# A change to a kernel

A Trainium2 kernel in raw Bass. Each change is traced through the code before it is run; then its result is given, and at the end why.

## The inputs

From the reference program:

~~~python
kernel_name = 'mk_gnn_resnorm_d4_gnn_r32_54dcc8'
~~~

The reference program's inputs, by name, type and shape:

~~~text
x: float32 [3125, 128]
src: int32 [100000]
dst: int32 [100000]
edge_type_8: int32 [100000]
L0_gnn_W1: float32 [128, 128]
L0_gnn_b1: float32 [128]
L0_gnn_W2: float32 [128, 128]
L0_gnn_b2: float32 [128]
L1_gnn_weight: float32 [8, 128, 128]
L1_gnn_self_weight: float32 [128, 128]
L1_gnn_bias: float32 [128]
L2_gnn_W_self: float32 [128, 128]
L2_gnn_b_self: float32 [128]
L2_gnn_W_neigh: float32 [128, 128]
L2_gnn_b_neigh: float32 [128]
L2_gnn_W_gate: float32 [128, 256]
L2_gnn_b_gate: float32 [128]
L2_gnn_ln_gamma: float32 [128]
L2_gnn_ln_beta: float32 [128]
L3_gnn_W1: float32 [128, 512]
L3_gnn_a_src1: float32 [8, 64]
L3_gnn_a_dst1: float32 [8, 64]
L3_gnn_b1: float32 [512]
L3_gnn_W2: float32 [512, 512]
L3_gnn_a_src2: float32 [8, 64]
L3_gnn_a_dst2: float32 [8, 64]
L3_gnn_b2: float32 [512]
L3_gnn_W3: float32 [512, 128]
L3_gnn_a_src3: float32 [1, 128]
L3_gnn_a_dst3: float32 [1, 128]
L3_gnn_b3: float32 [128]
~~~

## The kernel

This version passes the check below. Parts that the changes do not touch are left out, as marked.

~~~python
from contextlib import ExitStack
import concourse.bass as bass
from concourse import mybir
F32 = mybir.dt.float32
I32 = mybir.dt.int32
F16 = mybir.dt.float16
ALU = mybir.AluOpType
ACT = mybir.ActivationFunctionType
AX = mybir.AxisListType.X
P = 128
N = 3125
E = 100000
D = 128
R = 8
HEADS, HID = 8, 64
HC = HEADS * HID
HALF = (HC + HEADS) // 2
N_LOOP = 625
WINDOWS = -(-N // P)
W = WINDOWS + WINDOWS % 2
NP = W * P
B = 4
GROUP = B * P
GROUPS = -(-E // GROUP)
V = GROUPS + WINDOWS - 1
UNROLL = 4
AHEAD = 3
TILES = -(-E // P)
T_PAD = -(-TILES // UNROLL) * UNROLL
DEG_LO = 25
DEG_HI = N // DEG_LO
CW = 16
CW_BLOCK = P // CW
C_WINDOWS = WINDOWS * CW_BLOCK
CB = 2
C_GROUPS = -(-E // (CB * P))
CV = -(-(C_GROUPS + C_WINDOWS - 1) // UNROLL) * UNROLL
C_COLS = WINDOWS * CW
RING = 8
STORE_LAG = 4
LOOP_W = -(-N_LOOP // P)
ROW = HC + 2 * HEADS
LN_EPS = 1e-5
SLOPE = 0.2
TINY = 1e-37
N_CONST = 13
assert V % UNROLL == 0 and W % 2 == 0 and DEG_HI * DEG_LO == N and CW_BLOCK == RING
PHASES = [("blocks", "plain"), ("dense", "gcn1"), ("blocks", "plain"), ("dense", "gcn2"),
          ("dense", "rel"), ("dense", "self"), ("pass", "norm"), ("blocks", "plain"), ("dense", "mix"), ("dense", "gate"),
          ("dense", "h1"), ("pass", "att8"), ("dense", "h2"), ("pass", "att8"), ("dense", "h3"), ("blocks", "att1")]
L0_SUM1, L0_SUM2, L2_SUM = (k for k, x in enumerate(PHASES) if x == ("blocks", "plain"))
N_WEIGHTS = 9 + 2 + 2 + 3 + 6 + 2 + 3
DENSE = {"gcn1": (1, D, 0), "gcn2": (1, D, 0), "rel": (1, R * D, R * D), "self": (1, D, 0), "mix": (2, D, 0),
# ... lines 54 to 68 left out
def before(phase, name):
    return sum(gained(*PHASES[k]).get(name, 0) for k in range(phase))
def gnn_kernel(nc, a, out):
    ctx = ExitStack()
    with ctx:
        def sb(name, shape, dt=F32):
            return ctx.enter_context(nc.sbuf_tensor(name, shape, dt))
        def ps(name, shape):
            return ctx.enter_context(nc.psum_tensor(name, shape, F32))
        sems = {}
        def sem(name):
            if name not in sems:
                sems[name] = ctx.enter_context(nc.semaphore(name))
            return sems[name]
        c_matrix = nc.dram_tensor("c_matrix", [WINDOWS, P, CW_BLOCK, C_COLS], F32).ap()
        degree_rows = nc.dram_tensor("degree_rows", [NP * R], F32).ap()
        rel_table = nc.dram_tensor("rel_table", [NP, R * D], F32).ap()
        att_table = [nc.dram_tensor(f"att_table{k}", [NP, ROW], F32).ap() for k in range(2)]
        target_rows = nc.dram_tensor("target_rows", [2, NP], F32).ap()
# ... lines 88 to 92 left out
        iota_visit = sb("iota_visit", [P, CV])
        iota_row = sb("iota_row", [P, C_WINDOWS])
        iota_node = sb("iota_node", [P, DEG_LO])
        iota_deg = sb("iota_deg", [P, DEG_LO * R], F16)
        iota_16 = sb("iota_16", [P, P], F16)
        iota_c = sb("iota_c", [P, C_COLS], F16)
        window_of = sb("window_of", [P, V + UNROLL], I32)
        c_window = sb("c_window", [P, CV], I32)
        c_slot = sb("c_slot", [P, CV], I32)
        c_keep = sb("c_keep", [P, CV])
        c_end = sb("c_end", [P, C_WINDOWS], I32)
        edge_row = sb("edge_row", [P, V + AHEAD, B], I32)
        edge_rel_row = sb("edge_rel_row", [P, V + AHEAD, B], I32)
# ... lines 106 to 114 left out
        ab = sb("ab", [P, W, 2 * HEADS])
        rel_degree = sb("rel_degree", [P, DEG_LO * R])
        node_degree = sb("node_degree", [P, DEG_LO])
        uf = sb("uf", [P, W, 2 * HEADS])
        tv = sb("tv", [P, W, 2 * HEADS])
# ... lines 120 to 133 left out
        rows_g = sb("rows_g", [P, 2, B, ROW])
        rows_w = sb("rows_w", [P, 2, B, HC + HEADS])
        onehot = sb("onehot", [P, UNROLL, B, P])
        onehot_t = sb("onehot_t", [P, 2, B, P])
        index_now = sb("index_now", [P, UNROLL, B], I32)
        factor = sb("factor", [P, B, 2 * HEADS])
        coef = sb("coef", [P, B])
# ... lines 141 to 146 left out
        CH, CCH = -(-GROUPS // P), -(-C_GROUPS // P)
        taken = [0]
        def scratch(cols, dt=F32):
            part = flat[:, taken[0]:taken[0] + cols]
            taken[0] += cols
            assert taken[0] <= W * (HC + HEADS)
            return part if dt is F32 else part.bitcast(dt)
# ... lines 154 to 157 left out
        select = scratch(CH * V).rearrange("p (c v) -> p c v", c=CH)
        c_select = scratch(CCH * CV).rearrange("p (c v) -> p c v", c=CCH)
        free_order = scratch(2 * T_PAD, I32).rearrange("p (k t) -> p k t", k=2)
        deg_hi, deg_lo, deg_tmp = scratch(T_PAD), scratch(T_PAD), scratch(T_PAD)
        deg_int = scratch(T_PAD, I32)
        g_flat = rows_g[:, :, :, :].rearrange("p s b c -> p (s b c)")
        w_flat = rows_w[:, :, :, :].rearrange("p s b c -> p (s b c)")
        TH = 100
        below = w_flat[:, 0:TH * DEG_LO].rearrange("p (k d) -> p k d", k=TH)
        above = sb("above", [P, C_WINDOWS])
        step_row = sb("step_row", [P, C_WINDOWS])
        step_int = sb("step_int", [P, C_WINDOWS], I32)
        step_col = sb("step_col", [P, 4])
        window_f = sb("window_f", [P, CV])
        group_f = sb("group_f", [P, CV])
        reached = w_flat[:, 0:2 * CV].rearrange("p (c v) -> p c v", c=2)
        c_lo = sb("c_lo", [P, CV + 1, CB])
        c_key = sb("c_key", [P, CV + 1, CB])
        deg_hot = w_flat[:, 0:UNROLL * DEG_LO * R // 2].bitcast(F16).rearrange("p (u c) -> p u c", u=UNROLL)
        hi_hot = g_flat[:, CW_BLOCK * C_COLS:CW_BLOCK * C_COLS + UNROLL * P // 2].bitcast(F16).rearrange("p (u c) -> p u c", u=UNROLL)
        lo_hot = onehot[:, :, :, :].rearrange("p u b c -> p (u b c)")[:, 0:UNROLL * CB * P // 2].bitcast(F16) \
            .rearrange("p (u b c) -> p u b c", u=UNROLL, b=CB)
        key_hot = w_flat[:, 0:UNROLL * CB * C_COLS // 2].bitcast(F16).rearrange("p (u b c) -> p u b c", u=UNROLL, b=CB)
        c_int = tile_t[:, :, :].rearrange("p s c -> p (s c)")[:, 0:CV].bitcast(I32).rearrange("p (k v) -> p k v", k=2)
        ring = g_flat[:, 0:RING * C_COLS].rearrange("p (k c) -> p k c", k=RING)
        cat = flat[:, 0:W * 2 * D].rearrange("p (w c) -> p w c", w=W)
        z = flat[:, W * 2 * D:W * 3 * D].rearrange("p (w c) -> p w c", w=W)
        acc = flat[:, W * 3 * D:W * (4 * D + 1)].rearrange("p (w c) -> p w c", w=W)
        spare = rows_w[:, :, :, :].rearrange("p s b c -> p (s b c)")[:, 0:W * D].rearrange("p (w c) -> p w c", w=W)
        setup_rows = g_flat
        c_block = flat[:, 0:2 * CW_BLOCK * C_COLS].rearrange("p (s d h) -> p s d h", s=2, h=WINDOWS)
        slope1 = g_flat[:, 0:CW_BLOCK * C_COLS].rearrange("p (d h) -> p d h", h=WINDOWS)
        slope2 = flat[:, W * 2 * D:W * 2 * D + CW_BLOCK * C_COLS].rearrange("p (d h) -> p d h", h=WINDOWS)
        h_one = w_flat[:, 0:W * (D + 1)].rearrange("p (w c) -> p w c", w=W)
        target_now = tile_t[:, :, 0:2 * P].rearrange("p s (k d) -> p s k d", k=2)
        att_rows = {"h1": setup_rows[:, 0:2 * HC].rearrange("p (k c) -> p k c", k=2),
                    "h2": setup_rows[:, 2 * HC:4 * HC].rearrange("p (k c) -> p k c", k=2),
                    "h3": setup_rows[:, 4 * HC:4 * HC + 2 * D].rearrange("p (k c) -> p k c", k=2)}
# ... lines 196 to 198 left out
        ps_t = ps("ps_t", [P, 2, 512])
        ps_v = ps("ps_v", [P, 2, 512])
        BIAS = {}
        for k, name in enumerate(["L0_gnn_b1", "L0_gnn_b2", "L1_gnn_bias", "L2_gnn_b_self", "L2_gnn_b_neigh",
                                  "L2_gnn_b_gate", "L2_gnn_ln_gamma", "L2_gnn_ln_beta", "L3_gnn_b3"]):
            BIAS[name] = rows[:, k * D:(k + 1) * D]
        def over_windows(row):
            return row.unsqueeze(1).to_broadcast([P, W, row.shape[-1]])
        def over_features(column, n=D):
            return column.unsqueeze(2).to_broadcast([P, column.shape[1], n])
        def gather_table(phase):
            att_before = sum(1 for k in range(phase) if PHASES[k] == ("pass", "att8"))
            kind = PHASES[phase][1]
            if kind == "norm":
                return rel_table.rearrange("n (r c) -> (n r) c", c=D), edge_rel_row, D
            return att_table[att_before], edge_row, ROW
        def lookup_values(kind):
            return (rel_norm, R) if kind == "norm" else (tv, 2 * HEADS)
        def loop_tiles(eng, head, body):
            head()
            body(0, 0, 0, False)
            body(1, 1, 0, False)
            with eng.Fori(1, W // 2 - 1) as i:
                body(i * 2, 0, i, False)
                body(i * 2 + 1, 1, i, False)
            body(W - 2, 0, W // 2 - 1, False)
            body(W - 1, 1, W // 2 - 1, True)
        def loop_blocks(eng, body):
            body(0, 0, 0)
            body(1, 1, 0)
            with eng.Fori(1, WINDOWS // 2) as i:
                body(i * 2, 0, i)
                body(i * 2 + 1, 1, i)
            body(WINDOWS - 1, 0, WINDOWS // 2)
        def later(n, at):
            return not isinstance(n, int) or n >= at
        def loop_visits(eng, head, body, tail, visits=V):
            head()
            for n in range(UNROLL):
                body(n, n)
            with eng.Fori(1, visits // UNROLL) as i:
                for k in range(UNROLL):
                    body(i * UNROLL + k, k)
            tail()
        N_TARGETS = (CW, P)
        N_EDGE_LOADS = 2 * (-(-(C_GROUPS - 1) // P) + 1) + 3 * (-(-(GROUPS - 1) // P) + 1)
        WALKS = [(C_WINDOWS, CV, C_GROUPS, CB, 2), (WINDOWS, V, GROUPS, B, 3)]
        def ordered(walk, k, b, half):
            if walk == 0:
                return (ps_sum, ps_tail, ps_t, ps_v)[2 * k + b][:, half, 0:CV // 2]
            return (ps_tail, ps_sum, ps_t)[k][:, b // 2, b % 2 * 256 + half * (V // 2):b % 2 * 256 + (half + 1) * (V // 2)]
        block = ctx.enter_context(nc.Block())
        @block.sync
        def _(sp):
            sp.wait_ge(sem("lists_cleared"), 3)
            for k, name in enumerate(["dst", "edge_type_8"]):
                whole = E // P
                sp.dma_start(free_order[:, k, 0:whole], a[name][0:whole * P].rearrange("(p t) -> p t", p=P)).then_inc(sem("free_loaded"), 16)
                sp.dma_start(free_order[0:E - whole * P, k, whole:whole + 1],
                             a[name][whole * P:E].rearrange("(p t) -> p t", t=1)).then_inc(sem("free_loaded"), 16)
            for lists, names, groups, size in ((c_raw, ("src", "dst"), C_GROUPS, CB * P), (raw, ("src", "dst", "edge_type_8"), GROUPS, GROUP)):
                for k, name in enumerate(names):
                    for g in range(0, groups - 1, P):
# ... lines 262 to 272 left out
                sp.dma_start(row, a[name].partition_broadcast(P)).then_inc(sem("weights_loaded"), 16)
# ... lines 274 to 284 left out
                    sp.dma_start(att_rows[name][:, k, :], a[f"L3_gnn_a_{side}{layer}"].rearrange("h c -> (h c)").partition_broadcast(P)).then_inc(sem("weights_loaded"), 16)
            for k in range(2):
                sp.dma_start(bias_wide[:, k, :], a[f"L3_gnn_b{k + 1}"].partition_broadcast(P)).then_inc(sem("weights_loaded"), 16)
# ... lines 288 to 293 left out
            sp.wait_ge(sem("c_walk_ready"), 1)
            for w in range(RING - STORE_LAG, RING):
                sp.sem_inc(sem(f"c_stored{w}"), 16)
            with sp.Fori(0, WINDOWS) as j:
                for w in range(CW_BLOCK):
                    end = sp.value_load(c_end[0:1, bass.ds(j * CW_BLOCK + w, 1)], min_val=1, max_val=CV)
                    sp.wait_ge(sem("c_added"), end)
                    sp.dma_start(c_matrix[bass.ds(j, 1), :, w, :].rearrange("j p c -> p (j c)"), ring[:, w, :]).then_inc(sem(f"c_stored{w}"), 16)
                    sp.wait_ge(sem(f"c_stored{(w - STORE_LAG) % RING}"), j * 16 + 16)
                    sp.sem_inc(sem("c_windows_free"), 1)
            for w in range(RING - STORE_LAG, RING):
                sp.wait_ge(sem(f"c_stored{w}"), WINDOWS * 16 + 16)
                sp.sem_inc(sem("c_windows_free"), 1)
            att = 0
            for phase, (kind, what) in enumerate(PHASES):
                if kind == "blocks":
# ... lines 310 to 315 left out
                    def load_block(j, s, turn):
                        if later(j, 2):
                            sp.wait_ge(sem("block_summed"), summed + j - 1)
                        sp.dma_start(flat[:, s * CW_BLOCK * C_COLS:(s + 1) * CW_BLOCK * C_COLS],
                                     c_matrix[bass.ds(j, 1), :, :, :].rearrange("j p w c -> p (j w c)")).then_inc(sem(f"block_loaded{s}"), 16)
                        if what == "att1":
                            for k in range(2):
                                sp.dma_start(tile_t[:, s, k * P:(k + 1) * P], target_rows[k, bass.ds(j * P, P)].partition_broadcast(P)
                                             ).then_inc(sem(f"target_loaded{s}"), 16)
                    loop_blocks(sp, load_block)
                if kind == "dense" and DENSE[what][2]:
                    cols = DENSE[what][2]
                    table = {"rel": rel_table, "h1": att_table[0], "h2": att_table[1]}[what]
                    copied, stored = before(phase, "product_copied"), before(phase, "row_stored")
                    with sp.Fori(0, W // 2) as i:
                        for s in range(2):
                            sp.wait_ge(sem("product_copied"), copied + i * 2 + s + 1)
                            sp.dma_start(table[bass.ds((i * 2 + s) * P, P), 0:cols], tile_out[:, s, 0:cols]).then_inc(sem(f"row_stored{s}"), 16)
                    for s in range(2):
                        sp.wait_ge(sem(f"row_stored{s}"), stored + W // 2 * 16)
# ... lines 336 to 347 left out
        def _(pool):
# ... lines 349 to 356 left out
            pool.iota(iota_col[:, :], pattern=[[1, P]], base=0, channel_multiplier=0,
                      allow_small_or_imprecise_dtypes=True).then_inc(sem("constants"), 1)
            pool.iota(iota_part[:, :], pattern=[[0, 1]], base=0, channel_multiplier=1,
                      allow_small_or_imprecise_dtypes=True).then_inc(sem("constants"), 1)
            pool.iota(iota_rel[:, :, :], pattern=[[0, B], [1, R]], base=0, channel_multiplier=0,
                      allow_small_or_imprecise_dtypes=True).then_inc(sem("constants"), 1)
            for tile, pattern, base, across in (
                    (iota_visit[:, :], [[1, CV]], 0, 0), (iota_row[:, :], [[1, C_WINDOWS]], 0, 0), (iota_node[:, :], [[1, DEG_LO]], 0, DEG_LO),
                    (iota_deg[:, :], [[1, DEG_LO * R]], 0, 0), (iota_c[:, :], [[1, C_COLS]], 0, 0), (iota_16[:, :], [[1, P]], 0, 0)):
                pool.iota(tile, pattern=pattern, base=base, channel_multiplier=across,
                          allow_small_or_imprecise_dtypes=True).then_inc(sem("constants"), 1)
            pool.memset(zero_row[:, :], 0.0).then_inc(sem("constants"), 1)
            pool.iota(loop_mask[:, :], pattern=[[P, LOOP_W]], base=0, channel_multiplier=1,
                      allow_small_or_imprecise_dtypes=True).then_inc(sem("constants"), 1)
            pool.memset(ones[:, :], 1.0).then_inc(sem("constants"), 1)
            passes = 0
# ... lines 373 to 381 left out
                    def slope_one(j, s, turn):
                        pool.wait_ge(sem(f"target_loaded{s}"), turn * 32 + 32)
                        if later(j, 1):
                            pool.wait_ge(sem("slopes_joined"), j)
                        pool.tensor_tensor(slope1, uf[:, 0:WINDOWS, 0].unsqueeze(1).to_broadcast([P, P, WINDOWS]),
                                           target_now[:, s, 0, :].unsqueeze(2).to_broadcast([P, P, WINDOWS]), ALU.mult
                                           ).then_inc(sem("slope1_made"), 1)
# ... lines 389 to 415 left out
        def functions_before(what):
            if what not in ("att8", "att1"):
                return []
            nh, at = (HEADS if what == "att8" else 1), 0
            return [(uf[:, :, at:at + nh], ACT.Exp, 1.0), (uf[:, :, at + nh:at + 2 * nh], ACT.Exp, SLOPE),
                    (tv[:, :, 0:nh], ACT.Exp, 1 - SLOPE), (tv[:, :, nh:2 * nh], ACT.Exp, SLOPE - 1)]
        def functions_after(what):
            norm = [(stat[:, :], ACT.Sqrt, 1.0)]
            if what in ("gcn2", "norm", "att1"):
                return norm
            if what == "gate":
                return [(z, ACT.Sigmoid, 1.0)] + norm + norm
            if what == "att8":
                return [(setup_rows[:, 0:n * HC], ACT.Exp, 1.0) for n in elu_parts()]
            return []
        def elu_parts():
            most = 2 * B * ROW // HC
            return [min(most, W - w) for w in range(0, W, most)]
        @block.scalar
        def _(act):
# ... lines 436 to 441 left out
            for phase, (kind, what) in enumerate(PHASES):
# ... lines 443 to 446 left out
                if kind == "blocks":
                    summed = before(phase, "block_summed")
                    cols = D + 1 if what == "att1" else D
                    def copy_block(j, s, turn):
                        act.wait_ge(sem("block_summed"), summed + j + 1)
                        act.activation(acc[:, bass.ds(j, 1), 0:cols], ps_sum[:, s:s + 1, 0:cols], ACT.Copy).then_inc(sem("block_copied"), 1)
                    loop_blocks(act, copy_block)
                if kind == "pass":
# ... lines 455 to 457 left out
                    def stage_index(n, k):
                        if later(n, UNROLL):
                            act.wait_ge(sem("sum_ready"), summed + n - UNROLL + 1)
                        act.activation(index_now[:, k % UNROLL:k % UNROLL + 1, :], index[:, bass.ds(n, 1), :], ACT.Copy).then_inc(sem("index_staged"), 1)
                    def copy_onehot(m, k):
                        s = k % 2
                        act.wait_ge(sem("transposed"), turned + m + 1)
                        if later(m, 2):
                            act.wait_ge(sem("looked_up"), looked + m - 1)
                        act.activation(onehot_t[:, s, :, :].rearrange("p b c -> p (b c)"), ps_t[:, s, :],
                                       ACT.Copy).then_inc(sem("transposed_copied"), 1)
                    def start():
                        for n in range(AHEAD):
                            stage_index(n, n)
                        copy_onehot(0, 0)
                        copy_onehot(1, 1)
                    def visit(n, k):
                        copy_onehot(n + 2, k + 2)
                        stage_index(n + AHEAD, k + AHEAD)
                    loop_visits(act, start, visit, lambda: None)
                elif kind == "dense":
                    chunks, cols, to_table = DENSE[what]
                    turned, product, stored = (before(phase, x) for x in ("tile_transposed", "product_ready", "row_stored"))
                    def copy_tile(w, s):
                        act.wait_ge(sem("tile_transposed"), turned + w + 1)
                        if later(w, 2):
                            act.wait_ge(sem("product_ready"), product + w - 1)
                        act.activation(tile_t[:, s, 0:chunks * P], ps_t[:, s, 0:chunks * P], ACT.Copy).then_inc(sem("tile_copied"), 1)
                    def copy_product(w, s, turn):
                        act.wait_ge(sem("product_ready"), product + w + 1)
                        if what == "h3":
                            act.activation(h_one[:, bass.ds(w, 1), 0:D], ps_sum[:, s:s + 1, 0:D], ACT.Copy)
                            act.activation(ab[:, bass.ds(w, 1), 0:2], ps_sum[:, s:s + 1, D:D + 2], ACT.Copy).then_inc(sem("product_copied"), 1)
                            return
                        if not to_table:
                            act.activation(z[:, bass.ds(w, 1), :], ps_sum[:, s:s + 1, 0:D], ACT.Copy).then_inc(sem("product_copied"), 1)
                            return
                        if later(w, 2):
                            act.wait_ge(sem(f"row_stored{s}"), stored + turn * 16)
                        act.activation(tile_out[:, s, 0:min(to_table, 512)], ps_sum[:, s, 0:min(to_table, 512)], ACT.Copy)
                        if what == "rel":
                            last = act.activation(tile_out[:, s, 512:1024], ps_tail[:, s, :], ACT.Copy)
                        else:
                            last = act.activation(ab[:, bass.ds(w, 1), :], ps_tail[:, s:s + 1, 0:2 * HEADS], ACT.Copy)
                        last.then_inc(sem("product_copied"), 1)
                    def tile(w, s, turn, last):
                        if not last:
                            copy_tile(w + 1, 1 - s)
                        copy_product(w, s, turn)
                    loop_tiles(act, lambda: copy_tile(0, 0), tile)
                for buffer, f, scale in functions_after(what):
                    asked += 1
                    act.wait_ge(sem("function_asked"), asked)
                    act.activation(buffer, buffer, f, scale=scale).then_inc(sem("function_done"), 1)
        @block.tensor
        def _(pe):
            def degree_tile(t, k):
                pe.wait_ge(sem("degree_col_ready"), t + 1)
                pe.matmul(ps_v[:, 0, 0:DEG_LO * R], hi_hot[:, k, :], deg_hot[:, k, :],
                          start=(isinstance(t, int) and t == 0), stop=True, skip_group_check=True).then_inc(sem("degree_added"), 1)
            loop_visits(pe, lambda: None, degree_tile, lambda: None, T_PAD)
            for n, (windows, visits, groups, tiles, values) in enumerate(WALKS):
                pe.wait_ge(sem("above_ready"), n + 1)
                pe.matmul(ps_v[:, 0, 0:windows - 1], ones[:, :], above[:, 0:windows - 1], start=True, stop=True)
                for c in range(-(-(windows - 1) // P)):
                    k = min(P, windows - 1 - c * P)
                    last = pe.matmul(ps_v[0:k, 1, c:c + 1], above[:, c * P:c * P + k], ones[:, 0:1], start=True, stop=True)
                last.then_inc(sem("above_summed"), 1)
                pe.wait_ge(sem("reached_ready"), n + 1)
                parts = -(-(windows - 1) // P)
                for half in range(2):
                    for c in range(parts):
                        k = min(P, windows - 1 - c * P)
                        last = pe.matmul(ps_t[:, half, 0:visits // 2], ones[0:k, :], reached[0:k, c, half * (visits // 2):(half + 1) * (visits // 2)],
                                         start=(c == 0), stop=(c == parts - 1))
                last.then_inc(sem("windows_summed"), 1)
                pe.wait_ge(sem("select_ready"), n + 1)
                pick, source = (c_select, c_list) if n == 0 else (select, p_list)
                chunks = -(-groups // P)
                for k in range(values):
                    for b in range(tiles):
                        for half in range(2):
                            for c in range(chunks):
                                last = pe.matmul(ordered(n, k, b, half), source[:, c, k, b * P:(b + 1) * P],
                                                 pick[:, c, half * (visits // 2):(half + 1) * (visits // 2)], start=(c == 0), stop=(c == chunks - 1))
                last.then_inc(sem("lists_ordered"), 1)
            pe.wait_ge(sem("weights_loaded"), 16 * N_WEIGHTS)
            pe.wait_ge(sem("lists_taken"), 2)
            for k in range(4):
                last = pe.transpose(ps_t[:, 0, k * P:(k + 1) * P], tile_in[:, 0, k * P:(k + 1) * P], ident[:, :])
            last.then_inc(sem("weights_turned"), 1)
            pe.wait_ge(sem("weights_ready"), 2 + 1)
            def count_pairs(n, k):
                pe.wait_ge(sem("c_key_ready"), n + 1)
                if later(n, 2):
                    pe.wait_ge(sem("c_added"), n - 1)
                for b in range(CB):
                    last = pe.matmul(ps_sum[:, k % 2, 0:C_COLS], lo_hot[:, k, b, :], key_hot[:, k, b, :], start=(b == 0), stop=(b == CB - 1))
                last.then_inc(sem("c_summed"), 1)
            loop_visits(pe, lambda: None, count_pairs, lambda: None, CV)
            for phase, (kind, what) in enumerate(PHASES):
                at = {x: before(phase, x) for x in ("onehot_ready", "transposed_copied", "weighted", "gathered", "sum_added",
                                                    "tile_staged", "tile_copied", "product_copied", "block_copied", "block_weighed",
                                                    "block_loaded0", "block_loaded1")}
                if kind == "blocks":
                    rows_of = {L0_SUM1: z, L0_SUM2: z, L2_SUM: x_cur}.get(phase, h_one)
                    cols = D + 1 if what == "att1" else D
                    if what == "att1":
                        pe.wait_ge(sem("targets_ready"), 1)
                        pe.transpose(ps_v[0:2 * W, 0, 0:P], tile_in[:, 0, 0:2 * W], ident[:, :]).then_inc(sem("targets_transposed"), 1)
                    pe.wait_ge(sem("blocks_begun"), 1 + sum(PHASES[k][0] == "blocks" for k in range(phase)))
                    def sum_block(j, s, turn):
                        pe.wait_ge(sem(f"block_loaded{s}"), at[f"block_loaded{s}"] + turn * 16 + 16)
                        if what == "att1":
                            pe.wait_ge(sem("block_weighed"), at["block_weighed"] + j + 1)
                        if later(j, 2):
                            pe.wait_ge(sem("block_copied"), at["block_copied"] + j - 1)
                        for h in range(WINDOWS):
                            counts = slope2[:, :, h] if what == "att1" else c_block[:, s, :, h]
                            last = pe.matmul(ps_sum[:, s, 0:cols], counts, rows_of[:, h, 0:cols], start=(h == 0), stop=(h == WINDOWS - 1))
                        last.then_inc(sem("block_summed"), 1)
                    loop_blocks(pe, sum_block)
                elif kind == "pass":
                    values, n_values = lookup_values(what)
                    def turn_onehot(m, k):
                        s, o = k % 2, k % UNROLL
                        pe.wait_ge(sem("onehot_ready"), at["onehot_ready"] + m + 1)
                        for b in range(B):
                            last = pe.transpose(ps_t[:, s, b * P:(b + 1) * P], onehot[:, o, b, :], ident[:, :])
                        last.then_inc(sem("transposed"), 1)
                    def look_up(m, k):
                        s = k % 2
                        window = pe.value_load(window_of[0:1, bass.ds(m, 1)], min_val=0, max_val=WINDOWS - 1)
                        if later(m, 2):
                            pe.wait_ge(sem("weighted"), at["weighted"] + m - 1)
                        pe.wait_ge(sem("transposed_copied"), at["transposed_copied"] + m + 1)
                        for b in range(B):
                            last = pe.matmul(ps_v[:, s, b * n_values:(b + 1) * n_values], onehot_t[:, s, b, :],
                                             values[:, bass.ds(window, 1), 0:n_values], start=True, stop=True)
                        last.then_inc(sem("looked_up"), 1)
                    def sum_rows(n, k):
                        s = k % 2
                        pe.wait_ge(sem("weighted"), at["weighted"] + n + 1)
                        if later(n, 2):
                            pe.wait_ge(sem("sum_added"), at["sum_added"] + n - 1)
                        for b in range(B):
# ... lines 604 to 613 left out
                    def visit(n, k):
                        look_up(n + 1, k + 1)
                        turn_onehot(n + 2, k + 2)
                        sum_rows(n, k)
                    def start():
                        turn_onehot(0, 0)
                        look_up(0, 0)
                        turn_onehot(1, 1)
                    loop_visits(pe, start, visit, lambda: None)
                else:
                    chunks, cols, to_table = DENSE[what]
                    weights = {"gcn1": w_gcn[:, 0:1, :], "gcn2": w_gcn[:, 1:2, :], "rel": w_rel[:, :, :].rearrange("p r c -> p (r c)").unsqueeze(1),
                               "self": w_self[:, :].unsqueeze(1), "mix": w_mix, "gate": w_gate, "h1": w_h1, "h2": w_h2, "h3": w_h3}[what]
                    def turn_tile(w, s):
                        pe.wait_ge(sem("tile_staged"), at["tile_staged"] + w + 1)
                        if later(w, 2):
                            pe.wait_ge(sem("tile_copied"), at["tile_copied"] + w - 1)
                        for c in range(chunks):
                            last = pe.transpose(ps_t[:, s, c * P:(c + 1) * P], tile_in[:, s, c * P:(c + 1) * P], ident[:, :])
                        last.then_inc(sem("tile_transposed"), 1)
                    def product(w, s):
                        pe.wait_ge(sem("tile_copied"), at["tile_copied"] + w + 1)
                        if later(w, 2):
                            pe.wait_ge(sem("product_copied"), at["product_copied"] + w - 1)
                        for c in range(chunks):
                            for lo, bank in ((0, ps_sum), (512, ps_tail)):
                                n = min(512, cols - lo)
                                if n > 0:
                                    last = pe.matmul(bank[:, s, 0:n], tile_t[:, s, c * P:(c + 1) * P], weights[:, c, lo:lo + n],
                                                     start=(c == 0), stop=(c == chunks - 1))
                        last.then_inc(sem("product_ready"), 1)
                    def tile(w, s, turn, last):
                        if not last:
                            turn_tile(w + 1, 1 - s)
                        product(w, s)
                    loop_tiles(pe, lambda: turn_tile(0, 0), tile)
        @block.vector
        def _(dve):
            steps = 0
            def step(ins):
                nonlocal steps
                steps += 1
                ins.then_inc(sem("dve_step"), 1)
                dve.wait_ge(sem("dve_step"), steps)
            asked = 0
            def ask():
                nonlocal asked
                asked += 1
                dve.sem_inc(sem("function_asked"), 1)
                dve.wait_ge(sem("function_done"), asked)
            def tt(out_, x, y, op):
                step(dve.tensor_tensor(out_, x, y, op))
            def layer_norm(x, scratch):
                step(dve.tensor_reduce(stat[:, :], x, AX, ALU.add))
                step(dve.tensor_scalar(stat[:, :], stat[:, :], 1.0 / D, None, ALU.mult))
                tt(x, x, over_features(stat[:, :]), ALU.subtract)
                tt(scratch, x, x, ALU.mult)
                step(dve.tensor_reduce(stat[:, :], scratch, AX, ALU.add))
                step(dve.tensor_scalar(stat[:, :], stat[:, :], 1.0 / D, LN_EPS, ALU.mult, ALU.add))
                ask()
                step(dve.reciprocal(stat[:, :], stat[:, :]))
                tt(x, x, over_features(stat[:, :]), ALU.mult)
            dve.wait_ge(sem("constants"), N_CONST)
            dve.wait_ge(sem("free_loaded"), 64)
            step(dve.tensor_copy(deg_hi, free_order[:, 0, :]))
            step(dve.tensor_scalar(deg_lo, deg_hi, 1.0 / DEG_LO, 0.5 / DEG_LO - 0.5, ALU.mult, ALU.add))
            step(dve.tensor_copy(deg_int, deg_lo))
            step(dve.tensor_copy(deg_lo, deg_int))
            step(dve.scalar_tensor_tensor(out=deg_hi, in0=deg_lo, scalar=-float(DEG_LO), in1=deg_hi, op0=ALU.mult, op1=ALU.add))
            step(dve.tensor_scalar(deg_hi, deg_hi, float(R), None, ALU.mult))
            step(dve.tensor_copy(deg_tmp, free_order[:, 1, :]))
            tt(deg_tmp, deg_tmp, deg_hi, ALU.add)
            step(dve.tensor_copy(deg_hi, deg_lo))
            step(dve.tensor_copy(deg_lo, deg_tmp))
            dve.sem_inc(sem("degree_keys_ready"), 1)
            def degree_col(t, k):
                if later(t, UNROLL):
                    dve.wait_ge(sem("degree_added"), t - UNROLL + 1)
                dve.tensor_scalar(hi_hot[:, k, :], iota_16[:, :], deg_hi[:, bass.ds(t, 1)], None, ALU.is_equal)
                dve.tensor_scalar(deg_hot[:, k, :], iota_deg[:, :], deg_lo[:, bass.ds(t, 1)], None, ALU.is_equal).then_inc(sem("degree_col_ready"), 1)
            loop_visits(dve, lambda: None, degree_col, lambda: None, T_PAD)
            dve.wait_ge(sem("degree_added"), T_PAD)
            step(dve.tensor_copy(rel_degree[:, :], ps_v[:, 0, 0:DEG_LO * R]))
            dve.sem_inc(sem("degree_rows_made"), 1)
            step(dve.tensor_reduce(node_degree[:, :], rel_degree[:, :].rearrange("p (d r) -> p d r", r=R), AX, ALU.add))
            dve.wait_ge(sem("edges_loaded"), 16 * N_EDGE_LOADS)
            for n, (windows, visits, groups, tiles, values) in enumerate(WALKS):
                size = N_TARGETS[n]
                for k in range(0, windows - 1, TH):
                    m = min(TH, windows - 1 - k)
                    step(dve.tensor_scalar(step_row[:, 0:m], iota_row[:, k:k + m], 1.0, float(size), ALU.add, ALU.mult))
                    tt(below[:, 0:m, :], iota_node[:, :].unsqueeze(1).to_broadcast([P, m, DEG_LO]),
                       step_row[:, 0:m].unsqueeze(2).to_broadcast([P, m, DEG_LO]), ALU.is_ge)
                    tt(below[:, 0:m, :], below[:, 0:m, :], node_degree[:, :].unsqueeze(1).to_broadcast([P, m, DEG_LO]), ALU.mult)
                    step(dve.tensor_reduce(above[:, k:k + m], below[:, 0:m, :], AX, ALU.add))
                dve.sem_inc(sem("above_ready"), 1)
                int_list, float_list = ((c_raw, c_list), (raw, p_list))[n]
                for k in range(values):
                    step(dve.tensor_scalar(float_list[:, :, k, :], int_list[:, :, k, :], 1.0 if k == 1 else 0.0, None, ALU.add if k == 1 else ALU.max))
                dve.wait_ge(sem("above_summed"), n + 1)
                shift = (tiles * P).bit_length() - 1
                parts = -(-(windows - 1) // P)
                step(dve.tensor_scalar(step_int[:, 0:windows - 1], ps_v[:, 0, 0:windows - 1], -1.0, float(E), ALU.mult, ALU.add))
                step(dve.tensor_scalar(step_int[:, 0:windows - 1], step_int[:, 0:windows - 1], shift, None, ALU.arith_shift_right))
                step(dve.tensor_copy(step_row[:, 0:windows - 1], step_int[:, 0:windows - 1]))
# ... lines 719 to 723 left out
                for c in range(parts):
                    k = min(P, windows - 1 - c * P)
                    step(dve.tensor_scalar(step_int[0:k, c:c + 1], ps_v[0:k, 1, c:c + 1], -1.0, float(E), ALU.mult, ALU.add))
                    step(dve.tensor_scalar(step_int[0:k, c:c + 1], step_int[0:k, c:c + 1], shift, None, ALU.arith_shift_right))
                    step(dve.tensor_copy(step_col[0:k, c:c + 1], step_int[0:k, c:c + 1]))
# ... lines 729 to 738 left out
                for c in range(-(-groups // P)):
                    step(dve.tensor_scalar(pick[:, c, :], group_f[:, 0:visits], float(-c * P), iota_part[:, 0:1], ALU.add, ALU.is_equal))
                dve.sem_inc(sem("select_ready"), 1)
                if n == 0:
                    step(dve.tensor_copy(c_window[:, :], window_f[:, :]))
                    step(dve.tensor_scalar(c_slot[:, :], c_window[:, :], RING - 1, None, ALU.bitwise_and))
                    step(dve.memset(c_keep[:, 0:1], 0.0))
                    tt(c_keep[:, 1:CV], window_f[:, 1:CV], window_f[:, 0:CV - 1], ALU.is_equal)
                else:
                    step(dve.memset(window_of[:, :], 0))
# ... lines 749 to 777 left out
                    step(dve.memset(edge_dst[:, V:V + 2, :], -1.0))
                    step(dve.memset(edge_row[:, V:V + AHEAD, :], 0))
                    step(dve.memset(edge_rel_row[:, V:V + AHEAD, :], 0))
                dve.sem_inc(sem("lists_taken"), 1)
            step(dve.tensor_scalar(loop_mask[:, :], loop_mask[:, :], float(N_LOOP), None, ALU.is_lt))
            dve.wait_ge(sem("weights_loaded"), 16 * N_WEIGHTS)
            for name, weight, heads, c_head in (("h1", w_h1, HEADS, HID), ("h2", w_h2, HEADS, HID), ("h3", w_h3, 1, D)):
                cols = heads * c_head
                for c in range(DENSE[name][0]):
                    for side in range(2):
                        tt(setup_product[:, 0:cols], weight[:, c, 0:cols], att_rows[name][:, side, :], ALU.mult)
                        step(dve.tensor_reduce(weight[:, c, cols + side * heads:cols + (side + 1) * heads],
                                               setup_product[:, 0:cols].rearrange("p (h c) -> p h c", h=heads), AX, ALU.add))
            dve.sem_inc(sem("weights_ready"), 1)
            step(dve.memset(ring, 0.0))
            dve.sem_inc(sem("c_windows_free"), RING - STORE_LAG)
            dve.sem_inc(sem("c_walk_ready"), 1)
            def source_column(n, k):
                if later(n, UNROLL):
                    dve.wait_ge(sem("c_summed"), n - UNROLL + 1)
                for b in range(CB):
                    dve.tensor_scalar(lo_hot[:, k % UNROLL, b, :], iota_16[:, :],
                                      c_lo[:, bass.ds(n, 1), b:b + 1].rearrange("p v b -> p (v b)"), None, ALU.is_equal)
                    last = dve.tensor_scalar(key_hot[:, k % UNROLL, b, :], iota_c[:, :],
                                             c_key[:, bass.ds(n, 1), b:b + 1].rearrange("p v b -> p (v b)"), None, ALU.is_equal)
                last.then_inc(sem("c_key_ready"), 1)
            def add_window(n, k):
                window = dve.value_load(c_window[0:1, bass.ds(n, 1)], min_val=0, max_val=C_WINDOWS - 1)
                slot = dve.value_load(c_slot[0:1, bass.ds(n, 1)], min_val=0, max_val=RING - 1)
                dve.wait_ge(sem("c_windows_free"), window + 1)
                dve.wait_ge(sem("c_summed"), n + 1)
                if later(n, 1):
                    dve.wait_ge(sem("c_added"), n)
                dve.scalar_tensor_tensor(out=ring[:, bass.ds(slot, 1), :].rearrange("p k c -> p (k c)"),
                                         in0=ring[:, bass.ds(slot, 1), :].rearrange("p k c -> p (k c)"),
                                         scalar=c_keep[:, bass.ds(n, 1)], in1=ps_sum[:, k % 2, 0:C_COLS],
                                         op0=ALU.mult, op1=ALU.add).then_inc(sem("c_added"), 1)
            def count_visit(n, k):
                source_column(n + 1, k + 1)
                if later(n, 1):
                    add_window(n - 1, k + 1)
            loop_visits(dve, lambda: source_column(0, 0), count_visit, lambda: add_window(CV - 1, 1), CV)
            dve.wait_ge(sem("c_windows_free"), RING + C_WINDOWS)
            dve.wait_ge(sem("x_loaded"), 32)
            dve.wait_ge(sem("degrees_loaded"), 16)
            step(dve.tensor_reduce(count[:, :], rel_norm[:, :, :], AX, ALU.add))
            step(dve.tensor_scalar(dis[:, :], count[:, :], 1.0, None, ALU.add))
            ask()
# ... lines 826 to 830 left out
            for phase, (kind, what) in enumerate(PHASES):
# ... lines 832 to 836 left out
                if what in ("att8", "att1"):
# ... lines 838 to 849 left out
                    if what == "att1":
                        step(dve.tensor_copy(tile_in[:, 0, 0:2 * W].rearrange("p (k w) -> p w k", k=2), tv[:, :, 0:2]))
                        dve.sem_inc(sem("targets_ready"), 1)
                        dve.wait_ge(sem("targets_transposed"), 1)
                        step(dve.tensor_copy(tile_in[0:2 * W, 1, 0:P], ps_v[0:2 * W, 0, 0:P]))
                    dve.sem_inc(sem("factors_made"), 1)
                    tt(ab[:, 0:LOOP_W, 0:2 * nh], uf[:, 0:LOOP_W, 0:2 * nh], tv[:, 0:LOOP_W, 0:2 * nh], ALU.mult)
# ... lines 857 to 868 left out
                if kind == "blocks":
                    dve.sem_inc(sem("blocks_begun"), 1)
                    if what == "att1":
                        def weigh_block(j, s, turn):
                            shape = [P, P, WINDOWS]
                            dve.wait_ge(sem(f"target_loaded{s}"), turn * 32 + 32)
                            if later(j, 1):
                                dve.wait_ge(sem("block_summed"), at["block_summed"] + j)
                            dve.tensor_tensor(slope2, uf[:, 0:WINDOWS, 1].unsqueeze(1).to_broadcast(shape),
# ... lines 878 to 886 left out
                elif kind == "pass":
                    dve.sem_inc(sem("pass_begun"), 1)
                    def make_onehot(m, k):
                        if later(m, UNROLL):
                            dve.wait_ge(sem("sum_ready"), at["sum_ready"] + m - UNROLL + 1)
                        for b in range(B):
                            last = dve.tensor_scalar(onehot[:, k % UNROLL, b, :], iota_col[:, :],
                                                     edge_dst[:, bass.ds(m, 1), b:b + 1].rearrange("p v b -> p (v b)"), None, ALU.is_equal)
                        last.then_inc(sem("onehot_ready"), 1)
                    def relations(n, s):
                        return dve.tensor_tensor(rel_hot[:, s, :, :], iota_rel[:, :, :],
                                                 edge_type[:, bass.ds(n, 1), :].rearrange("p v b -> p (v b)").unsqueeze(2).to_broadcast([P, B, R]),
                                                 ALU.is_equal)
# ... lines 900 to 948 left out
                    def visit(n, k):
                        make_onehot(n + 2, k + 2)
                        weigh(n, k)
                        if later(n, 1):
                            add_sum(n - 1, k + 1)
                    def start():
                        make_onehot(0, 0)
                        make_onehot(1, 1)
# ... lines 957 to 960 left out
                else:
# ... lines 962 to 964 left out
                    def stage(w, s, turn, last):
                        if later(w, 2):
                            dve.wait_ge(sem("tile_transposed"), at["tile_transposed"] + w - 1)
                        dve.tensor_copy(tile_in[:, s:s + 1, 0:chunks * P], source[:, bass.ds(w, 1), 0:chunks * P]).then_inc(sem("tile_staged"), 1)
                    loop_tiles(dve, lambda: None, stage)
                    dve.wait_ge(sem("product_copied"), at["product_copied"] + W)
# ... lines 971 to 1034 left out
def kernel(**inputs):
# ... lines 1036 to 1040 left out
    for name, value in inputs.items():
        value = np.ascontiguousarray(value)
        arrays[f"in_{name}"] = value
        args[name] = nc.dram_tensor(f"in_{name}", value.shape, mybir.dt.from_np(value.dtype), kind="ExternalInput").ap()
    result = nc.dram_tensor("result", (N, D), F32, kind="ExternalOutput").ap()
# ... lines 1046 to 1048 left out
~~~

## The check

Each version is built for the chip and then run in the instruction-level simulator with its race detector on. The run must end, and the outputs must be finite and agree with the reference within bounds. A version can fail by a data race, a semaphore race, a deadlock, NaN or inf, wrong values, a read of memory that it has not written, or a refusal by the build. The simulator fills memory that was never written with NaN and refuses most reads of bytes that still belong to an earlier tile. The race detector takes semaphore waits and drains, with what follows from them, as order. Queue order serves between TensorE's matmuls and transposes, except in the row-tile case below; on another engine it does not order a compute instruction's write after an earlier compute instruction's read, whatever the distance. It also counts as data races, when nothing orders them, two engines on one PSUM bank and 32-partition quadrant, reads included; two matmuls from different row tiles of one tiling mode into one bank and quadrant; and two Pool instructions in which different Q7 cores both read or both write the same 16 partitions, the cores being counted from each operand's start partition. A wait on an engine's compute instruction covers its earlier compute instructions. Most reads of SBUF or PSUM bytes last written under another tensor's name are refused, padding included.

## Change 1, to the kernel above

~~~diff
--- before.py
+++ after.py
@@ -26,7 +26,7 @@
 UNROLL = 4
 AHEAD = 3
 TILES = -(-E // P)
-T_PAD = -(-TILES // UNROLL) * UNROLL
+T_PAD = -(-TILES // (2 * UNROLL)) * 2 * UNROLL
 DEG_LO = 25
 DEG_HI = N // DEG_LO
 CW = 16
@@ -173,8 +173,8 @@
         reached = w_flat[:, 0:2 * CV].rearrange("p (c v) -> p c v", c=2)
         c_lo = sb("c_lo", [P, CV + 1, CB])
         c_key = sb("c_key", [P, CV + 1, CB])
-        deg_hot = w_flat[:, 0:UNROLL * DEG_LO * R // 2].bitcast(F16).rearrange("p (u c) -> p u c", u=UNROLL)
-        hi_hot = g_flat[:, CW_BLOCK * C_COLS:CW_BLOCK * C_COLS + UNROLL * P // 2].bitcast(F16).rearrange("p (u c) -> p u c", u=UNROLL)
+        deg_hot = w_flat[:, 0:UNROLL * DEG_LO * R].bitcast(F16).rearrange("p (u c) -> p u c", u=2 * UNROLL)
+        hi_hot = g_flat[:, 0:UNROLL * P].bitcast(F16).rearrange("p (u c) -> p u c", u=2 * UNROLL)
         lo_hot = onehot[:, :, :, :].rearrange("p u b c -> p (u b c)")[:, 0:UNROLL * CB * P // 2].bitcast(F16) \
             .rearrange("p (u b c) -> p u b c", u=UNROLL, b=CB)
         key_hot = w_flat[:, 0:UNROLL * CB * C_COLS // 2].bitcast(F16).rearrange("p (u b c) -> p u b c", u=UNROLL, b=CB)
@@ -240,6 +240,12 @@
                 for k in range(UNROLL):
                     body(i * UNROLL + k, k)
             tail()
+        def loop_batches(eng, body):
+            body(0, 0)
+            body(1, 1)
+            with eng.Fori(1, T_PAD // UNROLL // 2) as i:
+                body(i * 2, 0)
+                body(i * 2 + 1, 1)
         N_TARGETS = (CW, P)
         N_EDGE_LOADS = 2 * (-(-(C_GROUPS - 1) // P) + 1) + 3 * (-(-(GROUPS - 1) // P) + 1)
         WALKS = [(C_WINDOWS, CV, C_GROUPS, CB, 2), (WINDOWS, V, GROUPS, B, 3)]
@@ -511,11 +517,13 @@
                     act.activation(buffer, buffer, f, scale=scale).then_inc(sem("function_done"), 1)
         @block.tensor
         def _(pe):
-            def degree_tile(t, k):
-                pe.wait_ge(sem("degree_col_ready"), t + 1)
-                pe.matmul(ps_v[:, 0, 0:DEG_LO * R], hi_hot[:, k, :], deg_hot[:, k, :],
-                          start=(isinstance(t, int) and t == 0), stop=True, skip_group_check=True).then_inc(sem("degree_added"), 1)
-            loop_visits(pe, lambda: None, degree_tile, lambda: None, T_PAD)
+            def degree_batch(j, s):
+                pe.wait_ge(sem("degree_batch_ready"), j + 1)
+                for k in range(UNROLL):
+                    last = pe.matmul(ps_v[:, 0, 0:DEG_LO * R], hi_hot[:, s * UNROLL + k, :], deg_hot[:, s * UNROLL + k, :],
+                                     start=(isinstance(j, int) and j == 0 and k == 0), stop=True, skip_group_check=True)
+                last.then_inc(sem("degree_batch_added"), 1)
+            loop_batches(pe, degree_batch)
             for n, (windows, visits, groups, tiles, values) in enumerate(WALKS):
                 pe.wait_ge(sem("above_ready"), n + 1)
                 pe.matmul(ps_v[:, 0, 0:windows - 1], ones[:, :], above[:, 0:windows - 1], start=True, stop=True)
@@ -548,6 +556,8 @@
             last.then_inc(sem("weights_turned"), 1)
             pe.wait_ge(sem("weights_ready"), 2 + 1)
             def count_pairs(n, k):
+                window = pe.value_load(c_window[0:1, bass.ds(n, 1)], min_val=0, max_val=C_WINDOWS - 1)
+                pe.wait_ge(sem("c_windows_free"), window + 1)
                 pe.wait_ge(sem("c_key_ready"), n + 1)
                 if later(n, 2):
                     pe.wait_ge(sem("c_added"), n - 1)
@@ -686,13 +696,16 @@
             step(dve.tensor_copy(deg_hi, deg_lo))
             step(dve.tensor_copy(deg_lo, deg_tmp))
             dve.sem_inc(sem("degree_keys_ready"), 1)
-            def degree_col(t, k):
-                if later(t, UNROLL):
-                    dve.wait_ge(sem("degree_added"), t - UNROLL + 1)
-                dve.tensor_scalar(hi_hot[:, k, :], iota_16[:, :], deg_hi[:, bass.ds(t, 1)], None, ALU.is_equal)
-                dve.tensor_scalar(deg_hot[:, k, :], iota_deg[:, :], deg_lo[:, bass.ds(t, 1)], None, ALU.is_equal).then_inc(sem("degree_col_ready"), 1)
-            loop_visits(dve, lambda: None, degree_col, lambda: None, T_PAD)
-            dve.wait_ge(sem("degree_added"), T_PAD)
+            def degree_onehots(j, s):
+                if later(j, 2):
+                    dve.wait_ge(sem("degree_batch_added"), j - 1)
+                for k in range(UNROLL):
+                    tile, slot = bass.ds(j * UNROLL + k, 1), s * UNROLL + k
+                    dve.tensor_scalar(hi_hot[:, slot, :], iota_16[:, :], deg_hi[:, tile], None, ALU.is_equal)
+                    last = dve.tensor_scalar(deg_hot[:, slot, :], iota_deg[:, :], deg_lo[:, tile], None, ALU.is_equal)
+                last.then_inc(sem("degree_batch_ready"), 1)
+            loop_batches(dve, degree_onehots)
+            dve.wait_ge(sem("degree_batch_added"), T_PAD // UNROLL)
             step(dve.tensor_copy(rel_degree[:, :], ps_v[:, 0, 0:DEG_LO * R]))
             dve.sem_inc(sem("degree_rows_made"), 1)
             step(dve.tensor_reduce(node_degree[:, :], rel_degree[:, :].rearrange("p (d r) -> p d r", r=R), AX, ALU.add))
@@ -793,8 +806,6 @@
             dve.sem_inc(sem("c_windows_free"), RING - STORE_LAG)
             dve.sem_inc(sem("c_walk_ready"), 1)
             def source_column(n, k):
-                if later(n, UNROLL):
-                    dve.wait_ge(sem("c_summed"), n - UNROLL + 1)
                 for b in range(CB):
                     dve.tensor_scalar(lo_hot[:, k % UNROLL, b, :], iota_16[:, :],
                                       c_lo[:, bass.ds(n, 1), b:b + 1].rearrange("p v b -> p (v b)"), None, ALU.is_equal)
@@ -802,9 +813,7 @@
                                              c_key[:, bass.ds(n, 1), b:b + 1].rearrange("p v b -> p (v b)"), None, ALU.is_equal)
                 last.then_inc(sem("c_key_ready"), 1)
             def add_window(n, k):
-                window = dve.value_load(c_window[0:1, bass.ds(n, 1)], min_val=0, max_val=C_WINDOWS - 1)
                 slot = dve.value_load(c_slot[0:1, bass.ds(n, 1)], min_val=0, max_val=RING - 1)
-                dve.wait_ge(sem("c_windows_free"), window + 1)
                 dve.wait_ge(sem("c_summed"), n + 1)
                 if later(n, 1):
                     dve.wait_ge(sem("c_added"), n)
~~~

### Trace

1. Hunks in order.
- `T_PAD` rounds to a multiple of 8; it sizes `free_order`, `deg_hi`, `deg_lo`, `deg_tmp`, `deg_int`.
- `deg_hot` grows to 8 slots in `w_flat`; `hi_hot` grows to 8 slots and moves to column 0 of `g_flat`.
- `loop_batches` is new.
- PE: `degree_batch` issues four matmuls into `ps_v[:, 0]`, with semaphores `degree_batch_ready` and `degree_batch_added`.
- PE: `count_pairs` gains a `value_load` of `c_window` and a wait on `c_windows_free`.
- DVE: `degree_onehots` replaces `degree_col`.
- DVE: `source_column` loses its `c_summed` wait.
- DVE: `add_window` loses its `c_windows_free` wait.

2. `T_PAD`. TILES = ceil(100000/128) = 782. Old: 196·4 = 784. New: 98·8 = 784. The scratch layout does not move. `loop_batches` runs j = 0, 1, then i = 1..97, so j ends at 195. That makes 196 batches, tiles 0..783, and the final wait is `T_PAD // UNROLL` = 196. The counts agree.

3. Degree handshake. Batch j uses slots s·4..s·4+3 with s = j % 2. Does DVE overwrite a slot under a matmul? For j = 2, `degree_batch_added >= 1` means that batch 0 is done; j = 100 waits for 99, batch 98; j = 195 waits for 194, batch 193, also s = 1. The increment sits on the last matmul. The Trainium skill, TensorE: Matmul & The Clock Gate, states that matmuls start and end in program order, so one increment covers all four. PE waits for `degree_batch_ready >= j + 1`, raised by the batch's last DVE instruction, and the check lets that wait cover the earlier seven. DVE cannot pass j + 2 before PE has passed that wait, and each semaphore has one incrementing engine. `start` is true for j = 0, k = 0 only, so 783 matmuls accumulate onto it in one bank.

4. `deg_hot`. It takes 800 fp32 columns, 1600 fp16, 8 slots of 200. `w_flat` holds 2·4·520 = 4160 columns. Its next printed user is `below`, written by DVE after the wait for 196. No overlap in time remains.

5. `hi_hot`. The old place was `CW_BLOCK * C_COLS` = 8·400 = 3200 to 3456. The new place is columns 0..511 of `g_flat`, 8 slots of 128 fp16. Who else holds those bytes? `setup_rows = g_flat`, and `att_rows["h1"] = setup_rows[:, 0:2 * HC]` is columns 0..1023, with side 0 in 0..511. `h2` takes 1024..2047 and `h3` 2048..2303. All three lay below 3200, clear of the old place. The new `hi_hot` coincides exactly with `att_rows["h1"][:, 0, :]`.

6. Writers of columns 0..511. The sync queue issues `sp.dma_start(att_rows[name][:, k, :], ...).then_inc(sem("weights_loaded"), 16)`. DVE writes `hi_hot[:, slot, :]` and PE reads it through the whole degree phase. Is the DMA ordered against either?
- DVE before the phase waits for `constants` and `free_loaded >= 64` only. Those four DMAs are issued at the head of the sync queue, before the `att_rows` load, and their completion says nothing of a later DMA.
- DVE waits for `weights_loaded` only after both walks, long after the degree phase.
- PE before `degree_batch` waits for `degree_batch_ready` only.
- The only printed sync wait ahead of the load is `lists_cleared >= 3`, which precedes the `free_order` loads and so precedes the degree phase.

Sync lines 262 to 272 and 274 to 284 are left out and are not guessed at. On the printed lines nothing orders the DMA write against the DVE writes or the PE reads of `hi_hot`: a data race in SBUF, present on every schedule.

7. Consequence for values. If the DMA lands first, the one-hots replace it. `tt(setup_product..., weight[:, c, 0:cols], att_rows[name][:, side, :], ALU.mult)` then reads fp16 one-hot pairs as fp32 for `h1`, side 0. If it lands in the phase, a matmul may take attention weights as a one-hot and the degrees are wrong. Both come after the unordered pair itself. `ring`, columns 0..3199, is cleared by `step(dve.memset(ring, 0.0))` after the degree phase and adds no conflict.

8. `source_column` without its wait. DVE order: `source_column(0)`, then per visit n `source_column(n + 1)` and `add_window(n - 1)`. Column m writes slot m % 4, last read by PE visit m − 4, which needs `c_summed >= m - 3`. Column m is issued in visit m − 1. Visit m − 2 ran `add_window(m - 3)` with `c_summed >= m - 2`. For m = 4: visit 2 waited for `c_summed >= 2`, and 1 is needed. For m = 300, 298 against 297. C_GROUPS = 391, C_WINDOWS = 200, CV = 592; for m = 592 the wait was 590 against 589. The removed wait is implied by `dve.wait_ge(sem("c_summed"), n + 1)`.

9. PE read of `c_window`. It is written by `step(dve.tensor_copy(c_window[:, :], window_f[:, :]))` in walk 0, before `lists_taken` is raised, and PE passes `lists_taken >= 2` before `count_pairs`. The operand is int32 in SBUF, the same form as PE's `value_load` of `window_of`, with n ≤ 591 inside CV.

10. Moved `c_windows_free` wait. `add_window(n)` waits for `c_summed >= n + 1`, raised by PE after it passed `c_windows_free >= window(n) + 1`, so the order follows through PE. What does the count mean? DVE adds 4. Sync adds 1 in its turn t after `c_stored` of window t − 4. For window w = 8, the count 9 needs turns 0..4, and turn 4 waits for `c_stored0 >= 16`, the store of window 0, whose slot window 8 reuses. For w = 199, the count 200 needs turn 195, which waits for the store of window 191, slot 7. The slot is free when DVE writes it.

11. Can the move deadlock? PE visit n needs sync turn w − 4, which needs `c_added` up to the end of window w − 4, visits before n. DVE issues `add_window(n - 1)` after `source_column(n + 1)`, which now has no wait, and needs, beside DVE's own `c_added >= n - 1`, only `c_summed >= n`. PE gave that before visit n. No cycle forms. The semaphore has two incrementers, but sync starts only after `c_walk_ready`, which DVE raises after its 4; each threshold is met by one increment. The closing `RING + C_WINDOWS` = 208 equals 4 + 200 + 4.

12. Weighing. The degree handshake, the dropped `c_summed` wait and the moved ring wait all close. One fault stands: `hi_hot` on top of `att_rows["h1"]` side 0, with the weight DMA unordered against the DVE writes and PE reads. It is met at the start of the run, ahead of any wrong value from step 7. The left-out sync lines are the remaining uncertainty. The forecast is a data race on `rows_g` columns 0..511.

Verdict before the run: it fails with a data race (chance of passing: 10 in 100).

### Result

The version failed with a data race.

~~~text
RaceCondition: Single-core race (core 0)
WRITE(rows_g) without proper synchronization with prior op READ(rows_g) which is PE instruction #9, but this WRITE is only synchronized with PE instructions through #0. The current op is SDMA packets on HWDGE queue of SP (qSPDynamicHW) engines 0,1,2,3,4,5,6,7,8,9,10,11,12,13,14,15 (#43 on engine 0).
Prior Instruction I-2231 :  PE Matmult wait:S[degree_batch_ready]>=R[PE_tmp_2228] out=[dt.float32@ps_v_set:[[1024, 128], [1, 200]]] in=[dt.float16@rows_w_set:[[8320, 128], [1, 200]], dt.float16@rows_g_set:[[8448, 128], [1, 128]]] start_tensor_calc=False stop_tensor_calc=True tile_size=(128, 128) tile_position=(0, 0) 
Current Instruction I-97 :  SP DMACopy out=[dt.float32@rows_g_set:[[4224, 128], [1, 512]]] in=[dt.float32@in_L3_gnn_a_src1_set:[[0, 128], [1, 512]]] queue=qSPDynamicHW mode=Copy oob_is_err=True cce_op=AluOpType.bypass single_packet=False ant_dge_precooked=True  update:S[weights_loaded]+=16
~~~

## Trying a fix

Steps 5 and 6 found it: in `rows_g`, the SP copy of `in_L3_gnn_a_src1` (I-97, 512 fp32 columns) overwrites `hi_hot`, read by PE I-2231 after `degree_batch_ready`. The repair must give the eight slots columns outside `att_rows`, which end at 2304.

~~~diff
--- before.py
+++ after.py
@@ -175,5 +175,5 @@
         c_key = sb("c_key", [P, CV + 1, CB])
         deg_hot = w_flat[:, 0:UNROLL * DEG_LO * R].bitcast(F16).rearrange("p (u c) -> p u c", u=2 * UNROLL)
-        hi_hot = g_flat[:, 0:UNROLL * P].bitcast(F16).rearrange("p (u c) -> p u c", u=2 * UNROLL)
+        hi_hot = g_flat[:, CW_BLOCK * C_COLS:CW_BLOCK * C_COLS + UNROLL * P].bitcast(F16).rearrange("p (u c) -> p u c", u=2 * UNROLL)
         lo_hot = onehot[:, :, :, :].rearrange("p u b c -> p (u b c)")[:, 0:UNROLL * CB * P // 2].bitcast(F16) \
             .rearrange("p (u b c) -> p u b c", u=UNROLL, b=CB)
~~~

`hi_hot` now takes columns 3200 to 3711 of the 4224 in `g_flat`, above `att_rows` and `ring`, so the attention loads no longer meet it. The batches, the dropped `c_summed` wait and the moved `c_windows_free` wait stay as in change 1. The added risk is a left-out user of columns 3456 to 3711, beyond the old `hi_hot`, or of the wider `deg_hot` in `w_flat`. The printed counts and orders close, so a pass is likely. Chance of passing: 88 in 100.

The patched version passed the check.

The run confirms that `hi_hot` at columns 3200 to 3711 meets no race in the simulator (the patched version was not run on a chip), nor does any left-out user of columns 3456 to 3711 or of the wider `deg_hot`. The patch cures the fault by separating the bytes, adds no wait and gives up only the move to column 0. Other columns were one repair, not the only one: a wait that holds the attention load until the last degree matmul has completed would also order the pair (not run). The other hunks passed together; none was tested alone.

## Why change 1 failed

The check supplies the rule: a DMA write and a PE read of the same bytes are ordered only by waits or drains. The original kernel had the same load; only placement protected it.

A chip can be harmed. The Trainium skill, Trainium Architecture — The Big Picture, calls unsynchronized access a real hazard: the attention row or a one-hot slot is overwritten unless the load lands after the last degree matmul (not run).

The trace in hindsight. Steps 5 and 6 decided it, and both hold. Step 6 rested partly on left-out sync lines; the message settles that doubt for the DMA against the PE read, one of the two pairs that the step named. The trace named no second fault. The patched version keeps the batch handshake, the dropped `c_summed` wait and the moved `c_windows_free` wait, and its pass agrees with steps 3, 8, 10 and 11 in the simulator. The wrong values of step 7 were not observed.

To carry over. When a view carved from a shared buffer moves or grows, list the column range of every other view of that buffer, including those filled by setup DMAs. For each overlap in which at least one use writes, find what orders the two uses: a wait or a drain, directly or through other engines, or queue order where the check lets it serve. Then see that no value is overwritten before its last read.
